# A change to a kernel

A Trainium2 kernel in raw Bass. Each change is traced through the code before it is run; then its result is given, and at the end why.

## The inputs

From the reference program:

~~~python
kernel_name = 'mk_seq_postln_d1_jaxref_r8_e93d8a'
~~~

The reference program's inputs, by name, type and shape:

~~~text
L0_attn_x: float32 [2, 2048, 128]
L0_attn_W_in: float32 [128, 512]
L0_attn_conv_w: float32 [256, 1, 4]
L0_attn_conv_b: float32 [256]
L0_attn_W_x: float32 [256, 33]
L0_attn_A_log: float32 [256, 16]
L0_attn_D_param: float32 [256]
L0_attn_dt_bias: float32 [256]
L0_attn_W_out: float32 [256, 128]
L0_ffn_w_gate: float32 [352, 128]
L0_ffn_w_up: float32 [352, 128]
L0_ffn_w_down: float32 [128, 352]
~~~

## The kernel

This version passes the check below.

~~~python
from contextlib import ExitStack
import concourse.bass as bass
from concourse import mybir
F32 = mybir.dt.float32
BF16 = mybir.dt.bfloat16
I32 = mybir.dt.int32
ALU = mybir.AluOpType
ACT = mybir.ActivationFunctionType
AX_X = mybir.AxisListType.X
P = 128
T = 512
TT = T // P
DM = 128
NH = 2
DI = NH * P
NS = 16
NTAP = 4
HALO = NTAP - 1
FI = 352
FJ = -(-FI // P)
FP = FJ * P
QB = 16
XBLK = TT * DM // QB
HBLK = TT * FI // QB
WCOLS = 2 * FP + FI
EPS = 1e-5
EXPONENT = 0x7F800000
HALF_BIT = 0x00400000
MAGIC = float(2 ** 22)
SHRINK = 1.0 + 2.0 ** -22
N_DECAY, N_DRIVE, N_H, N_CROW, N_PROD = 4, 4, 4, 4, 4
VEC_STATES = (13, 15)
PAIRED = (2, 8)
LOOK = 2
LAG = 2
WARM_UP = 18
WARM_UP_MORE = 5
HID_STEPS = (1, 2, 3, 4, 5, 6, 7, 10)
HID_PLACES = ((3, 0), (3, 1), (3, 2), (4, 0), (4, 1), (4, 2), (5, 0), (8, 0))
X1_PLACES = ((10, 2), (10, 2), (10, 2), (10, 2), (11, 0), (11, 1), (11, 2), (12, 2))
WEIGHT_PLACES = ((5, 0), (5, 1), (5, 2), (6, 0), (6, 2), (7, 0), (7, 2), (8, 0), (8, 2), (9, 2))
NORM1_PLACES = ((6, 1), (6, 2), (7, 0))
NORM2_PLACES = ((12, 2), (12, 2), (12, 2))
KEEP_LAG = 3
class Chunk:
    def __init__(self, block, side):
        self.block, self.side = block, side
        self.i = block * 2 + side
    def next(self):
        return Chunk(self.block, 1) if self.side == 0 else Chunk(self.block + 1, 0)
    def prev(self):
        return Chunk(self.block - 1, 1) if self.side == 0 else Chunk(self.block, 0)
def is_chunk(c, i):
    return isinstance(c.i, int) and c.i == i
def due(count):
    return not isinstance(count, int) or count > 0
def mamba_ffn_program(nc, x, W_in, conv_w, conv_b, W_x, A_log, D_param, dt_bias, W_out,
                      w_gate, w_up, w_down, eye, selector, out):
    n_seq, seq_len, _ = x.shape
    n_chunks = n_seq * seq_len // T
    assert n_seq == 2 and seq_len % T == 0 and n_chunks % 2 == 0
    ctx = ExitStack()
    with ctx:
        def sb(name, shape, dt=F32):
            return ctx.enter_context(nc.sbuf_tensor(name, shape, dt))
        def bank(name):
            return ctx.enter_context(nc.psum_tensor(name, [P, T], F32))
        def sem(name):
            return ctx.enter_context(nc.semaphore(name))
        ident = sb("ident", [P, P])
        sel = sb("sel", [3 * 2 * NS, 2 * NS, P], BF16)
        w_in = sb("w_in", [P, 2 * DI])
        taps_bc = sb("taps_bc", [P, DI, NTAP])
        w_conv = sb("w_conv", [P, NTAP, DI])
        conv_bias = sb("conv_bias", [P, NH])
        w_x = sb("w_x", [P, NH, 2 * NS + 1])
        w_dt = sb("w_dt", [P, NH, P])
        a_neg = sb("a_neg", [P, NH, NS])
        d_skip = sb("d_skip", [P, NH])
        dt_b = sb("dt_b", [P, NH])
        w_out = sb("w_out", [P, NH, DM])
        gate_t = sb("gate_t", [P, FP])
        up_t = sb("up_t", [P, FP])
        down_t = sb("down_t", [P, FJ, DM])
        zeros = sb("zeros", [P, T], BF16)
        minus_half = sb("minus_half", [P, TT])
        eps = sb("eps", [P, TT])
        minus_one = sb("minus_one", [P, TT])
        x_rows = sb("x_rows", [P, 2, TT, DM])
        x_t = sb("x_t", [P, 2, HALO + T])
        xc = sb("xc", [P, 2, NH, T])
        silu_z = sb("silu_z", [P, 2, NH, T])
        bc_rest = sb("bc_rest", [2 * NS, T])
        bc_mid = sb("bc_mid", [2 * NS, T], BF16)
        bc_parts = sb("bc_parts", [3 * 2 * NS, 2, T], BF16)
        dt_in = sb("dt_in", [P, NH, T])
        dt_e = sb("dt_e", [P, NH, T])
        dt = sb("dt", [P, 2, NH, T])
        u = sb("u", [P, 2, NH, T])
        decay = sb("decay", [P, N_DECAY, NH, T])
        drive = sb("drive", [P, N_DRIVE, NH, T])
        h = sb("h", [P, N_H, NH, T])
        c_row = sb("c_row", [P, N_CROW, T])
        prod = sb("prod", [P, N_PROD, NH, T])
        state = sb("state", [P, 2, NH, NS])
        y_gated = sb("y_gated", [P, NH, T])
        x_res = sb("x_res", [P, TT, DM])
        s1_rows = sb("s1_rows", [P, TT, DM])
        s2_rows = sb("s2_rows", [P, TT, DM])
        stats = sb("stats", [P, TT, 6])
        wait_carrier = sb("wait_carrier", [P, 1])
        mean_var = sb("mean_var", [P, 2, TT, 2])
        minus_mean = sb("minus_mean", [P, 2, TT])
        rstd = sb("rstd", [P, 2, TT])
        shift = sb("shift", [P, 2, TT])
        x1 = sb("x1", [P, 2, TT, DM])
        q_scale = sb("q_scale", [P, HBLK])
        q_inv = sb("q_inv", [P, HBLK])
        q_n = sb("q_n", [P, TT * FI])
        q_m = sb("q_m", [P, TT * FI])
        x1_q = sb("x1_q", [P, TT, DM])
        x1_qt = sb("x1_qt", [P, T])
        gate = sb("gate", [P, TT, FI])
        hid = sb("hid", [P, TT, FI])
        w_raw = gate[:, :, :].rearrange("p t f -> p (t f)")[:, 0:WCOLS]
        w_quant = hid[:, :, :].rearrange("p t f -> p (t f)")[:, 0:3 * FP]
        hid_q = sb("hid_q", [P, TT, FP])
        hid_qt = sb("hid_qt", [P, FJ, T])
        out_rows = sb("out_rows", [P, TT, DM])
        b_bank = [bank(f"b_bank{i}") for i in range(2)]
        c_bank = bank("c_bank")
        y_bank = [bank(f"y_bank{i}") for i in range(NH)]
        w_bank = [bank(f"w_bank{i}") for i in range(3)]
        loaded = sem("loaded")
        loaded_ffn = sem("loaded_ffn")
        zeros_ready = sem("zeros_ready")
        ws_pool = sem("ws_pool")
        ws_vec = sem("ws_vec")
        ws_act = sem("ws_act")
        ws_pe = sem("ws_pe")
        x_in = [sem(f"x_in{i}") for i in range(2)]
        x_turned = sem("x_turned")
        halo_moved = sem("halo_moved")
        xt_ready = sem("xt_ready")
        conv_done = sem("conv_done")
        xc_ready = sem("xc_ready")
        z_done = sem("z_done")
        z_ready = sem("z_ready")
        bc_done = sem("bc_done")
        bc_hi = sem("bc_hi")
        bc_r1 = sem("bc_r1")
        bc_mi = sem("bc_mi")
        bc_ready = sem("bc_ready")
        r_done = sem("r_done")
        v_ready = sem("v_ready")
        sp_abs = sem("sp_abs")
        sp_exp = sem("sp_exp")
        sp_ln = sem("sp_ln")
        dt_ready = sem("dt_ready")
        u_ready = sem("u_ready")
        b_rep = sem("b_rep")
        c_rep = sem("c_rep")
        c_ready = sem("c_ready")
        decay_ready = sem("decay_ready")
        drive_ready = sem("drive_ready")
        h_ready = sem("h_ready")
        state_kept = sem("state_kept")
        pool_prod = sem("pool_prod")
        vec_prod = sem("vec_prod")
        paired = sem("paired")
        summed = sem("summed")
        skip_ready = sem("skip_ready")
        y_out = sem("y_out")
        y_ready = sem("y_ready")
        xr_in = sem("xr_in")
        o_done = sem("o_done")
        res1 = sem("res1")
        bn1 = sem("bn1")
        mv1 = sem("mv1")
        var1 = sem("var1")
        mean1 = sem("mean1")
        rstd1 = sem("rstd1")
        shift1 = sem("shift1")
        x1_ready = sem("x1_ready")
        qx = sem("qx")
        qx_turned = sem("qx_turned")
        qxt_ready = sem("qxt_ready")
        gate_done = sem("gate_done")
        up_done = sem("up_done")
        gate_ready = sem("gate_ready")
        hid_ready = sem("hid_ready")
        qh = sem("qh")
        qh_turned = sem("qh_turned")
        qht_ready = sem("qht_ready")
        down_done = sem("down_done")
        res2 = sem("res2")
        bn2 = sem("bn2")
        mv2 = sem("mv2")
        var2 = sem("var2")
        mean2 = sem("mean2")
        rstd2 = sem("rstd2")
        shift2 = sem("shift2")
        rows_ready = sem("rows_ready")
        stored = sem("stored")
        def steps(c, s):
            return c.i * NS + (s + 1)
        def by_vector(c, s):
            return is_chunk(c, n_chunks - 1) and s in VEC_STATES
        def pool_prods(c, s):
            return c.i * NS + sum(not by_vector(c, t) for t in range(s + 1))
        def vec_prods(c, s):
            return sum(by_vector(c, t) for t in range(s + 1))
        def pairs(c, s):
            return c.i * len(PAIRED) + sum(t <= s for t in PAIRED)
        def back(c, s, n):
            s -= n
            while s < 0:
                c, s = c.prev(), s + NS
            if isinstance(c.i, int) and c.i < 0:
                return None
            return c, s
        def ahead(c, s, n):
            s += n
            while s >= NS:
                c, s = c.next(), s - NS
            return c, s
        up_bank = (w_bank[1], w_bank[2], w_bank[0], w_bank[1])
        gate_bank = (w_bank[0], w_bank[1], w_bank[2], w_bank[0])
        turn_qh_bank = (w_bank[2],) * FJ
        conv_bank = z_bank = (w_bank[0], w_bank[1])
        bc_bank, r_bank, turn_x_bank, turn_qx_bank = w_bank[0], w_bank[1], w_bank[2], w_bank[2]
        out_bank, down_bank = w_bank[2], w_bank[0]
        last_turn_qh_bank = (b_bank[0], b_bank[1], c_bank)
        last_down_bank = y_bank[1]
        def run(eng, body, tail):
            half = n_chunks // 2
            body(Chunk(-1, 1), True, False, False, False)
            body(Chunk(0, 0), True, True, False, False)
            body(Chunk(0, 1), True, True, True, False)
            body(Chunk(1, 0), True, True, True, True)
            with eng.Fori(1, half - 1, 1) as j:
                body(Chunk(j, 1), True, True, True, True)
                body(Chunk(j + 1, 0), True, True, True, True)
            body(Chunk(half - 1, 1), False, True, True, True)
            tail(Chunk(half - 1, 1), Chunk(half - 1, 0))
        n_loads, n_loads_ffn = 8, 7
        block = ctx.enter_context(nc.Block())
        @block.sync
        def _(sp):
            def load(dst, src, slow=False, to=loaded):
                sp.dma_start(dst, src, allow_slow_non_contiguous=slow).then_inc(to, 16)
            def load_rows(k):
                if due(k.i - 1):
                    sp.wait_ge(x_turned, k.i - 1)
                sp.dma_start(x_rows[:, k.side], rows_of(x, k)).then_inc(x_in[k.side], 16)
            def store(k):
                sp.wait_ge(rows_ready, k.i + 1)
                sp.dma_start(rows_of(out, k), out_rows[:, :, :]).then_inc(stored, 16)
            def rows_of(t, k):
                return t[k.side, bass.ds(k.block * T, T), :].rearrange("(t p) d -> p t d", p=P)
            load_rows(Chunk(0, 0))
            load(ident[:, :], eye)
            load(taps_bc[:, :, :], conv_w.rearrange("d o k -> o d k").broadcast_to([P, DI, NTAP]))
            load(w_in[:, :], W_in)
            load(conv_bias[:, :], conv_b.rearrange("(h p) -> p h", p=P), slow=True)
            load(w_x[:, :, :], W_x.rearrange("(h p) n -> p h n", p=P))
            load(dt_b[:, :], dt_bias.rearrange("(h p) -> p h", p=P), slow=True)
            load(a_neg[:, :, :], A_log.rearrange("(h p) n -> p h n", p=P))
            load(sel[:, :, :], selector)
            load_rows(Chunk(0, 1))
            load(d_skip[:, :], D_param.rearrange("(h p) -> p h", p=P), slow=True, to=loaded_ffn)
            load(w_out[:, :, :], W_out.rearrange("(h p) n -> p h n", p=P), to=loaded_ffn)
            load(w_raw[:, 2 * FP:WCOLS], w_down, to=loaded_ffn)
            sp.wait_ge(ws_pool, 5)
            full = FI // P * P
            for n, w in enumerate((w_gate, w_up)):
                load(w_raw[:, n * FP:n * FP + full].rearrange("p (j d) -> p j d", d=DM),
                     w[0:full, :].rearrange("(j p) d -> p j d", p=P), to=loaded_ffn)
                load(w_raw[0:FI - full, n * FP + full:(n + 1) * FP], w[full:FI, :], to=loaded_ffn)
            def body(c, A, B, C, D):
                n, m, q = c.next(), c.prev(), c.prev().prev()
                if A and due(n.i - 1):
                    load_rows(n)
                if C:
                    if due(m.i):
                        sp.wait_ge(res1, m.i)
                    sp.dma_start(x_res[:, :, :], rows_of(x, m)).then_inc(xr_in, 16)
                if D and not is_chunk(q, 0):
                    store(q.prev())
            def tail(m, q):
                sp.wait_ge(res1, m.i)
                sp.dma_start(x_res[:, :, :], rows_of(x, m)).then_inc(xr_in, 16)
                store(q.prev())
                store(q)
                store(m)
            run(sp, body, tail)
            sp.wait_ge(stored, 16 * (n_chunks + 1))
        @block.tensor
        def _(pe):
            mm, turn = nc.tensor.matmul, nc.tensor.transpose
            def warm_up(n_products):
                for _ in range(n_products):
                    mm(w_bank[0][:, :], zeros[:, 0:P], zeros[:, :], start=True, stop=True)
            pe.wait_ge(zeros_ready, 1)
            warm_up(WARM_UP)
            pe.wait_ge(loaded, 16 * n_loads)
            def turn_weights():
                pe.wait_ge(ws_vec, SETUP_Q)
                pe.wait_ge(xt_ready, 2)
                pe.wait_ge(v_ready, 2)
                pe.wait_ge(bc_r1, 2)
                for n in range(3):
                    for j in range(FJ):
                        last = turn(w_bank[n][:, j * P:(j + 1) * P],
                                    w_quant[:, (n * FJ + j) * P:(n * FJ + j + 1) * P], ident[:, :])
                    last.then_inc(ws_pe, 1)
            def turn_x(k):
                if due(k.i):
                    pe.wait_ge(xt_ready, k.i)
                if due(k.i - 2):
                    pe.wait_ge(hid_ready, (k.i - 3) * TT + 2)
                pe.wait_ge(x_in[k.side], (k.block + 1) * 16)
                for t in range(TT):
                    last = turn(turn_x_bank[:, t * P:(t + 1) * P], x_rows[:, k.side, t], ident[:, :])
                last.then_inc(x_turned, 1)
            def conv(k, half, first):
                if first == 0 and due(k.i):
                    if half == 0:
                        pe.wait_ge(bc_r1, k.i)
                    else:
                        pe.wait_ge(v_ready, k.i)
                if first == 0 and due(k.i - 2):
                    pe.wait_ge(hid_ready, (k.i - 3) * TT + 3 + half)
                pe.wait_ge(xt_ready, k.i + 1)
                if is_chunk(k, 0) and half == 0 and first == 0:
                    pe.wait_ge(ws_vec, SETUP_0)
                for tap in range(first, first + 2):
                    last = mm(conv_bank[half][:, :], w_conv[:, tap, half * P:(half + 1) * P],
                              x_t[:, k.side, tap:tap + T], start=tap == 0, stop=tap == NTAP - 1)
                if first + 2 == NTAP:
                    last.then_inc(conv_done, 1)
            def z(k, half):
                pe.wait_ge(xc_ready, k.i * NH + half + 1)
                mm(z_bank[half][:, :], w_in[:, DI + half * P:DI + (half + 1) * P], x_t[:, k.side, HALO:HALO + T],
                   start=True, stop=True).then_inc(z_done, 1)
            def bc(k):
                pe.wait_ge(xc_ready, (k.i + 1) * NH)
                pe.wait_ge(z_ready, k.i * NH + 1)
                for half in range(NH):
                    last = mm(bc_bank[0:2 * NS, :], w_x[:, half, 0:2 * NS], xc[:, k.side, half],
                              start=half == 0, stop=half == NH - 1)
                last.then_inc(bc_done, 1)
            def r(k):
                pe.wait_ge(xc_ready, (k.i + 1) * NH)
                pe.wait_ge(z_ready, (k.i + 1) * NH)
                if is_chunk(k, 0):
                    pe.wait_ge(ws_pool, 1)
                for half in range(NH):
                    last = mm(r_bank[:, :], w_dt[:, half], xc[:, k.side, half], start=half == 0, stop=half == NH - 1)
                last.then_inc(r_done, 1)
            def rows(c, s):
                if s == 0:
                    pe.wait_ge(bc_ready, c.i + 1)
                if p := back(c, s, 2):
                    pe.wait_ge(drive_ready, steps(*p))
                mm(b_bank[s % 2][:, :], sel[:, s], bc_parts[:, c.side], start=True, stop=True).then_inc(b_rep, 1)
                if p := back(c, s, 1):
                    pe.wait_ge(c_ready, steps(*p))
                mm(c_bank[:, :], sel[:, NS + s], bc_parts[:, c.side], start=True, stop=True).then_inc(c_rep, 1)
            def add(c, s):
                if s + 1 in PAIRED:
                    return
                if s == 0 and due(c.i):
                    pe.wait_ge(y_out, c.i)
                if s in PAIRED:
                    pe.wait_ge(paired, pairs(c, s))
                elif by_vector(c, s):
                    pe.wait_ge(vec_prod, vec_prods(c, s))
                else:
                    pe.wait_ge(pool_prod, pool_prods(c, s))
                for half in range(NH):
                    last = mm(y_bank[half][:, :], ident[:, :], prod[:, ring_of["prod"](c, s), half],
                              start=s == 0, stop=s == NS - 1)
                last.then_inc(summed, 2 if s in PAIRED else 1)
            def add_skip(c):
                pe.wait_ge(skip_ready, c.i + 1)
                for half in range(NH):
                    mm(y_bank[half][:, :], ident[:, :], y_gated[:, half], start=False, stop=False)
            def out_proj(m, A):
                if A:
                    pe.wait_ge(xt_ready, m.i + 3)
                elif due(m.i):
                    pe.wait_ge(hid_ready, (m.i - 1) * TT + 2)
                pe.wait_ge(y_ready, m.i + 1)
                for t in range(TT):
                    for half in range(NH):
                        last = mm(out_bank[:, t * P:(t + 1) * P], y_gated[:, half, t * P:(t + 1) * P],
                                  w_out[:, half], start=half == 0, stop=half == NH - 1)
                last.then_inc(o_done, 1)
            def turn_qx(m, B):
                if B and due(m.i):
                    pe.wait_ge(qht_ready, m.i * FJ)
                pe.wait_ge(qx, (m.i + 1) * QSTEPS)
                for t in range(TT):
                    last = turn(turn_qx_bank[:, t * P:(t + 1) * P], x1_q[:, t], ident[:, :])
                last.then_inc(qx_turned, 1)
            def gate_proj(m, t):
                mm(gate_bank[t][:, 0:FI], x1_qt[:, t * P:(t + 1) * P], gate_t[:, 0:FI],
                   start=True, stop=True).then_inc(gate_done, 1)
            def up_proj(m, t):
                mm(up_bank[t][:, 0:FI], x1_qt[:, t * P:(t + 1) * P], up_t[:, 0:FI],
                   start=True, stop=True).then_inc(up_done, 1)
            def gate_0_1_2(m, A, B):
                if not B:
                    pe.wait_ge(hid_ready, m.i * TT)
                elif due(m.i):
                    pe.wait_ge(res2, m.i)
                else:
                    pe.wait_ge(bc_r1, m.i + 3)
                if A:
                    pe.wait_ge(v_ready, m.i + 3)
                elif B:
                    pe.wait_ge(hid_ready, m.i * TT)
                pe.wait_ge(qxt_ready, m.i + 1)
                gate_proj(m, 0)
                gate_proj(m, 1)
                gate_proj(m, 2)
            def gate_3_up_0_1(q):
                pe.wait_ge(gate_ready, q.i * TT + 1)
                gate_proj(q, 3)
                pe.wait_ge(gate_ready, q.i * TT + 2)
                up_proj(q, 0)
                pe.wait_ge(gate_ready, q.i * TT + 3)
                up_proj(q, 1)
            def up_2_3(q):
                pe.wait_ge(gate_ready, q.i * TT + 4)
                up_proj(q, 2)
                pe.wait_ge(hid_ready, q.i * TT + 1)
                up_proj(q, 3)
            def turn_qh(q, j, B):
                if B:
                    if j == 0:
                        pe.wait_ge(res1, q.i + 2)
                    else:
                        pe.wait_ge(qht_ready, q.i * FJ + j)
                elif j == 0:
                    pe.wait_ge(drive_ready, n_chunks * NS)
                    pe.wait_ge(c_ready, n_chunks * NS)
                    pe.wait_ge(qht_ready, q.i * FJ)
                pe.wait_ge(qh, (q.i + 1) * QSTEPS)
                bank = (turn_qh_bank if B else last_turn_qh_bank)[j]
                for t in range(TT):
                    last = turn(bank[:, t * P:(t + 1) * P], hid_q[:, t, j * P:(j + 1) * P], ident[:, :])
                last.then_inc(qh_turned, 1)
            def down(q, A, B):
                if A:
                    pe.wait_ge(bc_r1, q.i + 4)
                if not B:
                    pe.wait_ge(y_out, n_chunks)
                    pe.wait_ge(res2, q.i)
                pe.wait_ge(qht_ready, (q.i + 1) * FJ)
                bank = down_bank if B else last_down_bank
                for t in range(TT):
                    for j in range(FJ):
                        last = mm(bank[:, t * P:(t + 1) * P], hid_qt[:, j, t * P:(t + 1) * P], down_t[:, j],
                                  start=j == 0, stop=j == FJ - 1)
                last.then_inc(down_done, 1)
            def body(c, A, B, C, D):
                n, m, q = c.next(), c.prev(), c.prev().prev()
                for s in range(NS):
                    if B:
                        if s == 0 and is_chunk(c, 0):
                            for first in range(LOOK):
                                rows(c, first)
                        if s + LOOK < NS or A:
                            rows(*ahead(c, s, LOOK))
                    if D and s == 0: gate_3_up_0_1(q)
                    if D and s == 1: up_2_3(q)
                    if s == 0 and is_chunk(c, 1): turn_weights()
                    if s == 1 and is_chunk(c, 1):
                        pe.wait_ge(ws_act, 2 + 3)
                    if A and s == 2: turn_x(n)
                    if A and not B and s == 2: warm_up(WARM_UP_MORE)
                    if A and s == 3: conv(n, 0, 0)
                    if A and s == 4: conv(n, 0, 2)
                    if C and s == 5: out_proj(m, A)
                    if A and s == 6: conv(n, 1, 0)
                    if A and s == 7: conv(n, 1, 2)
                    if A and s == 8:
                        z(n, 0)
                        z(n, 1)
                    if A and s == 9: bc(n)
                    if A and s == 10: r(n)
                    if D and s == 8: turn_qh(q, 0, B)
                    if D and s == 9: turn_qh(q, 1, B)
                    if D and s == 10: turn_qh(q, 2, B)
                    if D and s == 11: down(q, A, B)
                    if C and s == 13: turn_qx(m, B)
                    if C and s == 15: gate_0_1_2(m, A, B)
                    if B and s == 14: add_skip(c)
                    p = back(c, s, LAG)
                    if p and B:
                        add(*p)
            def tail(m, q):
                for s in range(NS - LAG, NS):
                    add(m, s)
                gate_3_up_0_1(q)
                up_2_3(q)
                out_proj(m, False)
                turn_qx(m, False)
                gate_0_1_2(m, False, False)
                gate_3_up_0_1(m)
                up_2_3(m)
                for k in (q, m):
                    for j in range(FJ):
                        turn_qh(k, j, False)
                    down(k, False, False)
            run(pe, body, tail)
        @block.scalar
        def _(act):
            fn = nc.scalar.activation
            act.wait_ge(loaded, 16 * n_loads)
            fn(a_neg[:, :, :], a_neg[:, :, :], ACT.Exp).then_inc(ws_act, 1)
            act.wait_ge(ws_act, 1)
            nc.scalar.mul(a_neg[:, :, :], a_neg[:, :, :], -1.0).then_inc(ws_act, 1)
            act.wait_ge(ws_act, 2)
            act.wait_ge(ws_vec, 3)
            def keep_weights():
                act.wait_ge(ws_pe, 3)
                nc.scalar.copy(gate_t[:, :], w_bank[0][:, 0:FP]).then_inc(ws_act, 1)
                nc.scalar.copy(up_t[:, :], w_bank[1][:, 0:FP]).then_inc(ws_act, 1)
                nc.scalar.copy(down_t[:, :, :],
                               w_bank[2][:, 0:FP].rearrange("p (j d) -> p j d", d=DM)).then_inc(ws_act, 1)
            def keep_x(k):
                if due((k.i - 1) * NH):
                    act.wait_ge(conv_done, (k.i - 1) * NH)
                if due((k.i - 1) * NH):
                    act.wait_ge(z_done, (k.i - 1) * NH)
                if due(k.i - 1):
                    act.wait_ge(xt_ready, k.i - 1)
                nc.scalar.copy(x_t[:, k.side, 0:HALO], x_t[:, k.side, T:T + HALO]).then_inc(halo_moved, 1)
                act.wait_ge(halo_moved, k.i + 1)
                act.wait_ge(x_turned, k.i + 1)
                nc.scalar.copy(x_t[:, k.side, HALO:HALO + T], turn_x_bank[:, :]).then_inc(xt_ready, 1)
            def silu_x(k, half):
                act.wait_ge(conv_done, k.i * NH + half + 1)
                if due(k.i - 1):
                    act.wait_ge(skip_ready, k.i - 1)
                    act.wait_ge(u_ready, k.i - 1)
                fn(xc[:, k.side, half], conv_bank[half][:, :], ACT.Silu,
                   bias=conv_bias[:, half:half + 1]).then_inc(xc_ready, 1)
            def silu_of_z(k, half):
                act.wait_ge(z_done, k.i * NH + half + 1)
                if due(k.i - 1):
                    act.wait_ge(y_ready, k.i - 1)
                fn(silu_z[:, k.side, half], z_bank[half][:, :], ACT.Silu).then_inc(z_ready, 1)
            def first_part(k):
                act.wait_ge(bc_done, k.i + 1)
                if not (isinstance(k.i, int) and k.i < 2):
                    if due((k.i - 1) * NS):
                        act.wait_ge(c_rep, (k.i - 1) * NS)
                    if due((k.i - 1) * NS):
                        act.wait_ge(b_rep, (k.i - 1) * NS)
                nc.scalar.copy(bc_parts[0:2 * NS, k.side], bc_bank[0:2 * NS, :]).then_inc(bc_hi, 1)
            def dt_raw(k):
                act.wait_ge(r_done, k.i + 1)
                if due(k.i):
                    act.wait_ge(dt_ready, k.i)
                for half in range(NH):
                    last = fn(dt_in[:, half], r_bank[:, :], ACT.Identity, bias=dt_b[:, half:half + 1])
                last.then_inc(v_ready, 1)
            def second_part(k):
                act.wait_ge(bc_r1, k.i + 1)
                if due(k.i):
                    act.wait_ge(bc_ready, k.i)
                nc.scalar.copy(bc_mid[:, :], bc_rest[:, :]).then_inc(bc_mi, 1)
                nc.scalar.copy(bc_parts[2 * NS:4 * NS, k.side], bc_rest[:, :]).then_inc(bc_mi, 1)
            def softplus(k):
                act.wait_ge(v_ready, k.i + 1)
                fn(dt_e[:, :, :], dt_in[:, :, :], ACT.Abs).then_inc(sp_abs, 1)
                act.wait_ge(sp_abs, k.i + 1)
                fn(dt_e[:, :, :], dt_e[:, :, :], ACT.Exp, scale=-1.0).then_inc(sp_exp, 1)
                act.wait_ge(sp_exp, k.i + 1)
                fn(dt_e[:, :, :], dt_e[:, :, :], ACT.Ln, bias=1.0).then_inc(sp_ln, 1)
            def step(c, s):
                if s == 0:
                    act.wait_ge(dt_ready, c.i + 1)
                if p := back(c, s, N_DECAY):
                    act.wait_ge(h_ready, steps(*p))
                for half in range(NH):
                    last = fn(decay[:, ring_of["decay"](c, s), half], dt[:, c.side, half], ACT.Exp,
                              scale=a_neg[:, half, s:s + 1])
                last.then_inc(decay_ready, 1)
                act.wait_ge(c_rep, steps(c, s))
                if p := back(c, s, N_CROW):
                    if by_vector(*p):
                        act.wait_ge(vec_prod, vec_prods(*p))
                    else:
                        act.wait_ge(pool_prod, pool_prods(*p))
                nc.scalar.copy(c_row[:, ring_of["c_row"](c, s)], c_bank[:, :]).then_inc(c_ready, 1)
            def keep_state(c, s):
                act.wait_ge(h_ready, steps(c, s))
                nc.scalar.copy(state[:, c.side, :, s], h[:, ring_of["h"](c, s), :, T - 1]).then_inc(state_kept, 1)
            def skip(c):
                if due(c.i):
                    act.wait_ge(o_done, c.i)
                for half in range(NH):
                    last = fn(y_gated[:, half], xc[:, c.side, half], ACT.Identity, scale=d_skip[:, half:half + 1])
                last.then_inc(skip_ready, 1)
            def y_from_psum(m):
                act.wait_ge(summed, (m.i + 1) * NS)
                for half in range(NH):
                    last = nc.scalar.copy(y_gated[:, half], y_bank[half][:, :])
                last.then_inc(y_out, 1)
            def silu_gate(m, t):
                act.wait_ge(gate_done, m.i * TT + t + 1)
                if due(m.i * TT):
                    act.wait_ge(hid_ready, m.i * TT)
                fn(gate[:, t], gate_bank[t][:, 0:FI], ACT.Silu).then_inc(gate_ready, 1)
            def keep_qx(m):
                act.wait_ge(qx_turned, m.i + 1)
                if due(m.i * TT):
                    act.wait_ge(up_done, m.i * TT)
                nc.scalar.copy(x1_qt[:, :], turn_qx_bank[:, :]).then_inc(qxt_ready, 1)
            def norm(k, which, rows, dst, shift_sem, free, free_count, done):
                act.wait_ge(shift_sem, k.i + 1)
                if due(free_count):
                    act.wait_ge(free, free_count)
                for t in range(TT):
                    last = fn(dst[:, t], rows[:, t], ACT.Identity, scale=rstd[:, which, t:t + 1],
                              bias=shift[:, which, t:t + 1])
                last.then_inc(done, 1)
            def norm1(k):
                norm(k, 0, s1_rows, x1[:, k.side], shift1, res2, k.i - 1, x1_ready)
            def norm2(k):
                norm(k, 1, s2_rows, out_rows, shift2, stored, (k.i + 1) * 16, rows_ready)
            def keep_qh(q, j, B):
                act.wait_ge(qh_turned, q.i * FJ + j + 1)
                if due(q.i):
                    act.wait_ge(down_done, q.i)
                nc.scalar.copy(hid_qt[:, j], (turn_qh_bank if B else last_turn_qh_bank)[j][:, :]).then_inc(qht_ready, 1)
            def exp_tables():
                nc.scalar.preload_act_table_set("natural_log_exp_and_others")
            exp_tables()
            def body(c, A, B, C, D):
                n, m, q = c.next(), c.prev(), c.prev().prev()
                for s in range(NS):
                    if B:
                        step(c, s)
                        if p := back(c, s, KEEP_LAG):
                            keep_state(*p)
                    if D and s == 1:
                        for t in range(TT):
                            silu_gate(q, t)
                        exp_tables()
                    if D and not is_chunk(q, 0) and s == 2: norm2(q.prev())
                    if C and s == 4: y_from_psum(m)
                    if B and s == 13: skip(c)
                    if s == 2 and is_chunk(c, 1): keep_weights()
                    if A and s == 4: keep_x(n)
                    if A and s == 9:
                        silu_x(n, 0)
                        silu_x(n, 1)
                        silu_of_z(n, 0)
                        silu_of_z(n, 1)
                        exp_tables()
                    if C and s == 10: norm1(m)
                    if D and s == 10: keep_qh(q, 0, B)
                    if A and s == 11:
                        first_part(n)
                    if D and s == 12: keep_qh(q, 2, B)
                    if A and s == 12:
                        dt_raw(n)
                        if not B:
                            second_part(n)
                        softplus(n)
                    if D and s == 11: keep_qh(q, 1, B)
                    if A and B and s == 13: second_part(n)
                    if C and s == 15: keep_qx(m)
            def tail(m, q):
                for t in range(TT):
                    silu_gate(q, t)
                norm2(q.prev())
                y_from_psum(m)
                norm1(m)
                keep_qx(m)
                for t in range(TT):
                    silu_gate(m, t)
                for k in (q, m):
                    for j in range(FJ):
                        keep_qh(k, j, False)
                    norm2(k)
            run(act, body, tail)
        @block.vector
        def _(vec):
            V = nc.vector
            def quantise(step, q, base, src, blocks, dst, spread_n, buffers=(q_n, q_m, q_scale, q_inv)):
                width = blocks * QB
                n_, m_ = buffers[0][:, 0:width], buffers[1][:, 0:width]
                scale, inv = buffers[2][:, 0:blocks], buffers[3][:, 0:blocks]
                by_block = lambda t: t.rearrange("p (b k) -> p b k", k=QB)
                if step > 1:
                    vec.wait_ge(q, base + step - 1)
                if step == 1:
                    V.tensor_reduce(scale, by_block(src), AX_X, ALU.max, apply_absolute_value=True).then_inc(q, 1)
                if step == 2:
                    V.tensor_scalar(scale, scale, 1.0 / 6.0, 1e-12, ALU.mult, ALU.max).then_inc(q, 1)
                if step == 3:
                    V.tensor_scalar(inv, scale, SHRINK, None, ALU.mult).then_inc(q, 1)
                if step == 4:
                    V.reciprocal(inv, inv).then_inc(q, 1)
                if step == 5:
                    V.tensor_tensor(by_block(n_), by_block(src), inv.unsqueeze(2).broadcast_to([P, blocks, QB]),
                                    ALU.mult).then_inc(q, 1)
                if step == 6:
                    V.tensor_scalar(m_.bitcast(I32), n_.bitcast(I32), EXPONENT, HALF_BIT,
                                    ALU.bitwise_and, ALU.bitwise_or).then_inc(q, 1)
                if step == 7:
                    V.tensor_scalar(m_, m_, 1.5, MAGIC, ALU.max, ALU.mult).then_inc(q, 1)
                if step == 8:
                    V.tensor_tensor(n_, n_, m_, ALU.add).then_inc(q, 1)
                if step == 9:
                    V.tensor_tensor(n_, n_, m_, ALU.subtract).then_inc(q, 1)
                if step == 10:
                    V.tensor_tensor(dst, spread_n(n_), shape_scale(scale, blocks, spread_n), ALU.mult).then_inc(q, 1)
            def shape_scale(t, blocks, shape):
                return t[:, 0:blocks].unsqueeze(2).broadcast_to([P, blocks, QB]) if shape is by_blocks else \
                    t[:, 0:blocks].rearrange("p (t b) -> p t b", t=TT).unsqueeze(3).broadcast_to(
                        [P, TT, blocks // TT, QB])
            def by_blocks(t):
                return t.rearrange("p (b k) -> p b k", k=QB)
            def by_tiles(t):
                return t.rearrange("p (t b k) -> p t b k", t=TT, k=QB)
            V.memset(state[:, :, :, :], 0.0).then_inc(ws_vec, 1)
            V.memset(x_t[:, :, T:T + HALO], 0.0).then_inc(ws_vec, 1)
            V.memset(hid_q[:, :, :], 0.0).then_inc(ws_vec, 1)
            vec.wait_ge(loaded, 16 * n_loads)
            for tap in range(NTAP):
                last = V.tensor_tensor(w_conv[:, tap], w_in[:, 0:DI], taps_bc[:, :, tap], ALU.mult)
            last.then_inc(ws_vec, 1)
            assert SETUP_0 == 4
            def quantise_weights(step):
                if step == 1:
                    vec.wait_ge(loaded_ffn, 16 * n_loads_ffn)
                if step == 10:
                    vec.wait_ge(ws_pool, 6)
                quantise(step, ws_vec, SETUP_0, w_raw[:, :], WCOLS // QB, by_blocks(w_quant[:, 0:WCOLS]), by_blocks)
            def quantise_x1(step, m, D, last=False):
                if step == 1:
                    if last:
                        vec.wait_ge(summed, n_chunks * NS)
                    elif D:
                        vec.wait_ge(qh, m.i * QSTEPS)
                    else:
                        vec.wait_ge(ws_vec, SETUP_Q)
                    vec.wait_ge(x1_ready, m.i + 1)
                if step == 10 and due(m.i):
                    vec.wait_ge(qx_turned, m.i)
                quantise(step, qx, m.i * QSTEPS, x1[:, m.side].rearrange("p t d -> p (t d)"), XBLK,
                         by_blocks(x1_q[:, :, :].rearrange("p t d -> p (t d)")), by_blocks,
                         tuple(prod[:, b % N_PROD, b // N_PROD] for b in range(4)) if last else
                         (q_n, q_m, q_scale, q_inv))
            def quantise_hid(step, q, last=False):
                if step == 1 and last:
                    vec.wait_ge(qh, q.i * QSTEPS)
                if step == 1:
                    vec.wait_ge(qx, (q.i + 1) * QSTEPS)
                    vec.wait_ge(hid_ready, (q.i + 1) * TT)
                if step == 10 and due(q.i):
                    vec.wait_ge(qh_turned, q.i * FJ)
                quantise(step, qh, q.i * QSTEPS, hid[:, :, :].rearrange("p t f -> p (t f)"), HBLK,
                         hid_q[:, :, 0:FI].rearrange("p t (b k) -> p t b k", k=QB), by_tiles)
            def drive_step(c, s):
                if s == 0:
                    vec.wait_ge(u_ready, c.i + 1)
                vec.wait_ge(b_rep, steps(c, s))
                if p := back(c, s, N_DRIVE):
                    vec.wait_ge(h_ready, steps(*p))
                row = b_bank[s % 2][:, :].unsqueeze(1).broadcast_to([P, NH, T])
                V.tensor_tensor(drive[:, ring_of["drive"](c, s)], u[:, c.side], row, ALU.mult).then_inc(drive_ready, 1)
            def scan_step(c, s, half):
                if half == 0:
                    vec.wait_ge(decay_ready, steps(c, s))
                    vec.wait_ge(drive_ready, steps(c, s))
                if half == 0 and (p := back(c, s, N_H)):
                    if by_vector(*p):
                        vec.wait_ge(vec_prod, vec_prods(*p))
                    else:
                        vec.wait_ge(pool_prod, pool_prods(*p))
                    vec.wait_ge(state_kept, steps(*p))
                last = V.tensor_tensor_scan(h[:, ring_of["h"](c, s), half], decay[:, ring_of["decay"](c, s), half],
                                            drive[:, ring_of["drive"](c, s), half],
                                            state[:, c.side, half, s:s + 1], ALU.mult, ALU.add)
                if half == NH - 1:
                    last.then_inc(h_ready, 1)
            def weigh(c, s):
                vec.wait_ge(c_ready, steps(c, s))
                vec.wait_ge(h_ready, steps(c, s))
                if p := back(c, s, N_PROD):
                    vec.wait_ge(summed, steps(*p))
                row = c_row[:, ring_of["c_row"](c, s)].unsqueeze(1).broadcast_to([P, NH, T])
                V.tensor_tensor(prod[:, ring_of["prod"](c, s)], h[:, ring_of["h"](c, s)], row,
                                ALU.mult).then_inc(vec_prod, 1)
            def bc_rest1(k):
                vec.wait_ge(bc_done, k.i + 1)
                vec.wait_ge(bc_hi, k.i + 1)
                if due(k.i * 2):
                    vec.wait_ge(bc_mi, k.i * 2)
                V.tensor_tensor(bc_rest[:, :], bc_bank[0:2 * NS, :], bc_parts[0:2 * NS, k.side],
                                ALU.subtract).then_inc(bc_r1, 1)
            def third_part(k):
                vec.wait_ge(bc_mi, (k.i + 1) * 2)
                V.tensor_tensor(bc_parts[4 * NS:6 * NS, k.side], bc_rest[:, :], bc_mid[:, :],
                                ALU.subtract).then_inc(bc_ready, 1)
            def softplus(k):
                vec.wait_ge(sp_ln, k.i + 1)
                if due(k.i - 1):
                    vec.wait_ge(decay_ready, (k.i - 1) * NS)
                V.scalar_tensor_tensor(dt[:, k.side], dt_in[:, :, :], 0.0, dt_e[:, :, :], ALU.max,
                                       ALU.add).then_inc(dt_ready, 1)
            def dt_times_x(k):
                vec.wait_ge(dt_ready, k.i + 1)
                vec.wait_ge(xc_ready, (k.i + 1) * NH)
                V.tensor_tensor(u[:, k.side], dt[:, k.side], xc[:, k.side], ALU.mult).then_inc(u_ready, 1)
            def gate_y(m):
                vec.wait_ge(y_out, m.i + 1)
                vec.wait_ge(z_ready, (m.i + 1) * NH)
                V.tensor_tensor(y_gated[:, :, :], y_gated[:, :, :], silu_z[:, m.side], ALU.mult).then_inc(y_ready, 1)
            def add_rows(k, bank, done, other, rows, rows_read, res):
                vec.wait_ge(done, k.i + 1)
                if due(k.i):
                    vec.wait_ge(rows_read, k.i)
                V.tensor_tensor(rows[:, :, :], bank[:, :].rearrange("p (t d) -> p t d", d=DM),
                                other, ALU.add).then_inc(res, 1)
            def row_stats(k, rows, res, bn):
                vec.wait_ge(res, k.i + 1)
                for t in range(TT):
                    V.bn_stats(stats[:, t], rows[:, t]).then_inc(bn, 1)
            def mean_and_variance(k, which, bn, mv):
                vec.wait_ge(bn, (k.i + 1) * TT)
                V.memset(wait_carrier[:, :], 0.0)
                for t in range(TT):
                    V.bn_aggr(mean_var[:, which, t], stats[:, t]).then_inc(mv, 1)
            def norm1_stats(m, part):
                if part == 0:
                    vec.wait_ge(xr_in, (m.i + 1) * 16)
                    add_rows(m, out_bank, o_done, x_res[:, :, :], s1_rows, x1_ready, res1)
                if part == 1: row_stats(m, s1_rows, res1, bn1)
                if part == 2: mean_and_variance(m, 0, bn1, mv1)
            def norm2_stats(q, part, B):
                if part == 0:
                    add_rows(q, down_bank if B else last_down_bank, down_done, x1[:, q.side], s2_rows, rows_ready, res2)
                if part == 1: row_stats(q, s2_rows, res2, bn2)
                if part == 2: mean_and_variance(q, 1, bn2, mv2)
            def hidden(m, t):
                vec.wait_ge(up_done, m.i * TT + t + 1)
                vec.wait_ge(gate_ready, m.i * TT + t + 1)
                V.tensor_tensor(hid[:, t], gate[:, t], up_bank[t][:, 0:FI], ALU.mult).then_inc(hid_ready, 1)
            def between(c, A, C, D, s, place):
                n, m, q = c.next(), c.prev(), c.prev().prev()
                at = (s, place)
                if D:
                    if at == (1, 2):
                        hidden(q, 0)
                        hidden(q, 1)
                    if at == (2, 2):
                        hidden(q, 2)
                        hidden(q, 3)
                    for step, where in enumerate(HID_PLACES):
                        if at == where: quantise_hid(HID_STEPS[step], q)
                if is_chunk(c, 0):
                    for step, where in enumerate(WEIGHT_PLACES):
                        if at == where: quantise_weights(step + 1)
                if C:
                    for part, where in enumerate(NORM1_PLACES):
                        if at == where: norm1_stats(m, part)
                    for step, where in enumerate(X1_PLACES):
                        if at == where: quantise_x1(HID_STEPS[step], m, D)
                if A:
                    if at == (11, 1): bc_rest1(n)
                    if at == (12, 1): softplus(n)
                    if at == (13, 1): third_part(n)
                if D:
                    for part, where in enumerate(NORM2_PLACES):
                        if at == where: norm2_stats(q, part, True)
            def body(c, A, B, C, D):
                if not B:
                    bc_rest1(c.next())
                    third_part(c.next())
                    softplus(c.next())
                    dt_times_x(c.next())
                    return
                if is_chunk(c, 0):
                    drive_step(c, 0)
                for s in range(NS):
                    if s + 1 < NS or A:
                        drive_step(*ahead(c, s, 1))
                    between(c, A, C, D, s, 0)
                    scan_step(c, s, 0)
                    between(c, A, C, D, s, 1)
                    scan_step(c, s, 1)
                    if by_vector(c, s):
                        weigh(c, s)
                    between(c, A, C, D, s, 2)
            def tail(m, q):
                gate_y(m)
                for t in range(TT):
                    hidden(q, t)
                quantise_hid(1, q)
                for part in range(3):
                    norm1_stats(m, part)
                for step in range(2, 8):
                    quantise_hid(step, q)
                for step in range(1, QSTEPS + 1):
                    quantise_x1(step, m, True, last=True)
                quantise_hid(10, q)
                for t in range(TT):
                    hidden(m, t)
                for step in range(1, 6):
                    quantise_hid(step, m, last=True)
                for part in range(3):
                    norm2_stats(q, part, False)
                for step in range(6, QSTEPS + 1):
                    quantise_hid(step, m)
                for part in range(3):
                    norm2_stats(m, part, False)
            run(vec, body, tail)
        @block.gpsimd
        def _(pool):
            G = nc.gpsimd
            G.memset(zeros[:, :], 0.0).then_inc(zeros_ready, 1)
            pool.wait_ge(loaded, 16 * n_loads)
            for half in range(NH):
                last = G.tensor_copy(w_dt[:, half], w_x[:, half, 2 * NS:2 * NS + 1].broadcast_to([P, P]))
            last.then_inc(ws_pool, 1)
            G.memset(minus_half[:, :], -0.5).then_inc(ws_pool, 1)
            G.memset(minus_one[:, :], -1.0).then_inc(ws_pool, 1)
            G.memset(out_rows[:, :, :], 0.0).then_inc(stored, 16)
            G.memset(eps[:, :], EPS).then_inc(ws_pool, 1)
            G.memset(w_raw[:, 0:2 * FP], 0.0).then_inc(ws_pool, 1)
            G.memset(w_quant[:, WCOLS:], 0.0).then_inc(ws_pool, 1)
            def weigh(c, s):
                pool.wait_ge(c_ready, steps(c, s))
                pool.wait_ge(h_ready, steps(c, s))
                if p := back(c, s, N_PROD):
                    pool.wait_ge(summed, steps(*p))
                row = c_row[:, ring_of["c_row"](c, s)].unsqueeze(1).broadcast_to([P, NH, T])
                G.tensor_tensor(prod[:, ring_of["prod"](c, s)], h[:, ring_of["h"](c, s)], row,
                                ALU.mult).then_inc(pool_prod, 1)
            def pair(c, s):
                pool.wait_ge(pool_prod, pool_prods(c, s))
                total = prod[:, ring_of["prod"](c, s)]
                G.tensor_tensor(total, total, prod[:, ring_of["prod"](c, s - 1)], ALU.add).then_inc(paired, 1)
            def inverse_deviation(k, which, mv, var, mean, rstd_sem, shift_sem, normed):
                if due(k.i):
                    pool.wait_ge(normed, k.i)
                pool.wait_ge(mv, (k.i + 1) * TT)
                G.tensor_tensor(rstd[:, which], mean_var[:, which, :, 1], eps[:, :], ALU.add).then_inc(var, 1)
                G.tensor_tensor(minus_mean[:, which], mean_var[:, which, :, 0], minus_one[:, :],
                                ALU.mult).then_inc(mean, 1)
                pool.wait_ge(var, k.i + 1)
                G.tensor_tensor(rstd[:, which], rstd[:, which], minus_half[:, :], ALU.pow).then_inc(rstd_sem, 1)
                pool.wait_ge(rstd_sem, k.i + 1)
                pool.wait_ge(mean, k.i + 1)
                G.tensor_tensor(shift[:, which], minus_mean[:, which], rstd[:, which], ALU.mult).then_inc(shift_sem, 1)
            def round_up(q, base, blocks):
                n_, m_ = q_n[:, 0:blocks * QB], q_m[:, 0:blocks * QB]
                pool.wait_ge(q, base + 7)
                G.tensor_tensor(n_, n_, m_, ALU.add).then_inc(q, 1)
            def round_down(q, base, blocks):
                n_, m_ = q_n[:, 0:blocks * QB], q_m[:, 0:blocks * QB]
                pool.wait_ge(q, base + 8)
                G.tensor_tensor(n_, n_, m_, ALU.subtract).then_inc(q, 1)
            pool.wait_ge(ws_pool, 6)
            def dt_times_x(k):
                pool.wait_ge(dt_ready, k.i + 1)
                pool.wait_ge(xc_ready, (k.i + 1) * NH)
                if due(k.i - 1):
                    pool.wait_ge(drive_ready, (k.i - 1) * NS)
                G.tensor_tensor(u[:, k.side], dt[:, k.side], xc[:, k.side], ALU.mult).then_inc(u_ready, 1)
            def gate_y(m):
                pool.wait_ge(y_out, m.i + 1)
                pool.wait_ge(z_ready, (m.i + 1) * NH)
                G.tensor_tensor(y_gated[:, :, :], y_gated[:, :, :], silu_z[:, m.side], ALU.mult).then_inc(y_ready, 1)
            def body(c, A, B, C, D):
                n, m, q = c.next(), c.prev(), c.prev().prev()
                for s in range(NS):
                    if B and not by_vector(c, s):
                        weigh(c, s)
                    if B and s in PAIRED:
                        pair(c, s)
                    if C and s == 2: gate_y(m)
                    if B and D and s == 4: round_up(qh, q.i * QSTEPS, HBLK)
                    if B and D and s == 5: round_down(qh, q.i * QSTEPS, HBLK)
                    if C and s == 6: inverse_deviation(m, 0, mv1, var1, mean1, rstd1, shift1, x1_ready)
                    if B and C and s == 10:
                        round_up(qx, m.i * QSTEPS, XBLK)
                        round_down(qx, m.i * QSTEPS, XBLK)
                    if D and s == 12: inverse_deviation(q, 1, mv2, var2, mean2, rstd2, shift2, rows_ready)
                    if A and B and s == 12: dt_times_x(n)
            def tail(m, q):
                inverse_deviation(m, 0, mv1, var1, mean1, rstd1, shift1, x1_ready)
                round_up(qh, q.i * QSTEPS, HBLK)
                round_down(qh, q.i * QSTEPS, HBLK)
                inverse_deviation(q, 1, mv2, var2, mean2, rstd2, shift2, rows_ready)
                inverse_deviation(m, 1, mv2, var2, mean2, rstd2, shift2, rows_ready)
            run(pool, body, tail)
QSTEPS = 10
SETUP_0 = 4
SETUP_Q = SETUP_0 + QSTEPS
RINGS = {"decay": N_DECAY, "drive": N_DRIVE, "h": N_H, "c_row": N_CROW, "prod": N_PROD}
ring_of = {name: (lambda c, s, n=n: s % n) for name, n in RINGS.items()}
_INS = ["L0_attn_x", "L0_attn_W_in", "L0_attn_conv_w", "L0_attn_conv_b", "L0_attn_W_x", "L0_attn_A_log",
        "L0_attn_D_param", "L0_attn_dt_bias", "L0_attn_W_out", "L0_ffn_w_gate", "L0_ffn_w_up", "L0_ffn_w_down"]
def kernel(**inputs):
    import ml_dtypes
    import numpy as np
    from concourse import bacc
    from concourse.bass_utils import run_bass_kernel_spmd
    nc = bacc.Bacc("TRN2", target_bir_lowering=False, num_devices=1)
    arrays, args = {}, []
    def give(name, a):
        arrays[name] = np.ascontiguousarray(a)
        args.append(nc.dram_tensor(name, a.shape, mybir.dt.from_np(a.dtype), kind="ExternalInput").ap())
    for name in _INS:
        give(f"in_{name}", np.asarray(inputs[name]))
    rows = 2 * NS
    give("eye", np.eye(P, dtype=np.float32))
    pick = np.tile(np.eye(rows, dtype=np.float32), (3, 1))
    give("selector", np.repeat(pick[:, :, None], P, axis=2).astype(ml_dtypes.bfloat16))
    shape = inputs["L0_attn_x"].shape
    out = nc.dram_tensor("out", shape, F32, kind="ExternalOutput").ap()
    mamba_ffn_program(nc, *args, out)
    r = run_bass_kernel_spmd(nc, [arrays], core_ids=[0])
    return r.results[0]["out"]
~~~

## The check

Each version is built for the chip and then run in the instruction-level simulator with its race detector on. The run must end, and the outputs must be finite and agree with the reference within bounds. A version can fail by a data race, a semaphore race, a deadlock, NaN or inf, wrong values, a read of memory that it has not written, or a refusal by the build. The simulator fills memory that was never written with NaN and refuses most reads of bytes that still belong to an earlier tile.

## Change 1, to the kernel above

~~~diff
--- before.py
+++ after.py
@@ -654,8 +654,8 @@
                             silu_gate(q, t)
                         exp_tables()
                     if D and not is_chunk(q, 0) and s == 2: norm2(q.prev())
-                    if C and s == 4: y_from_psum(m)
-                    if B and s == 13: skip(c)
+                    if C and s == 3: y_from_psum(m)
+                    if B and s == 7: skip(c)
                     if s == 2 and is_chunk(c, 1): keep_weights()
                     if A and s == 4: keep_x(n)
                     if A and s == 9:
~~~

### Trace

1. The diff has two hunks, both in the scalar body.
 - `y_from_psum(m)` moves from s 4 to s 3. It touches `y_bank`, `y_gated`, and the semaphores `summed` and `y_out`.
 - `skip(c)` moves from s 13 to s 7. It reads `xc` and `d_skip`, writes `y_gated`, waits on `o_done` and increments `skip_ready`.

2. Can `y_from_psum` at s 3 block the scalar queue for ever? It needs `summed >= (m.i + 1) * NS`. For c.i = 1 that is 16, met when `add(m,15)` runs on the tensor queue at s 1. Ahead of it there, `rows(c,3)` needs `c_ready` for (c,2), which scalar step 2 gives. `up_2_3` needs the four `silu_gate` results of s 1 and the first `hidden` at (1,2). In chunk 1, `pe.wait_ge(ws_act, 2 + 3)` needs `keep_weights` at s 2, still ahead of s 3. `add(m,15)` also needs the GpSimd product of (m,15), queued in the previous body. In a middle chunk 5 the numbers are `summed >= 80` and the same edges. No cycle.

3. Does the earlier copy clash over `y_gated`? Its previous reader is `add_skip(m)`, queued before `add(m,15)`. The Trainium skill (TensorE) has matmuls starting and completing in program order, so the `summed` value covers that read. `add(c,0)` with `start` waits for `y_out >= c.i`, which closes the bank reuse.

4. Can `skip(c)` at s 7 deadlock on `o_done >= c.i`? `out_proj(m)` is on the tensor queue at s 5. It waits for `xt_ready >= m.i + 3`, from `keep_x(n)` at scalar s 4, and for `y_ready >= m.i + 1`, from `gate_y(m)` at GpSimd s 2, which follows `y_out` at scalar s 3. `rows(c,7)` before it needs `c_ready` (c,6) and `drive_ready` (c,5); the former is scalar step 6. `add(c,2)` at tensor s 4 needs `pair(c,2)`, queued before `gate_y`. All of this precedes scalar s 7, so no cycle. In the last body A is false; `out_proj` then waits for `hid_ready` (m.i - 1) * 4 + 2, produced at (1,2) or before.

5. Is `y_gated` free when `skip` writes it at s 7? `gate_y(m)` was awaited by `out_proj`, whose last matmul increments `o_done`. The next reader, `add_skip(c)` at s 14, waits for `skip_ready >= c.i + 1`. Closed.

6. `skip` also reads `d_skip` through `scale=d_skip[:, half:half + 1]`. What orders that read after its load? The load is `load(d_skip[:, :], ..., to=loaded_ffn)`. The scalar queue waits for `loaded`, never `loaded_ffn`. The only wait is on the vector queue: `vec.wait_ge(loaded_ffn, 16 * n_loads_ffn)` in `quantise_weights(1)`, at place (5, 0) of chunk 0, which comes before `scan_step(c, 5, 0)`. So the first evidence is `h_ready >= 6`, or `drive_ready >= 7` + 1 from `drive_step(c,7)`, queued in s 6.

7. What has the scalar queue observed before `skip(0)` at s 7? `step(0,7)` waits for `h_ready` of (0,3), value 4. `keep_state(0,4)` waits for `h_ready >= 5`. Its `c_rep >= 8` comes from `rows(0,7)`, which needs `drive_ready >= 6`, that is `drive_step(0,5)`, queued in vector s 4. `c_row` reuse needs `pool_prod` of (0,3). Every one lies before the vector wait at (5, 0). `back(c, s, KEEP_LAG)` at s 7 gives 4, one short of the scan at 5.

8. Could another wait cover it? `keep_x(1)` at s 4 waits for `x_turned`, which follows `x_in[1]`; that load was issued before `d_skip`'s, and the Trainium skill (DMA) says DMAs on one queue do not complete in order anyway. In chunk 0 `due(c.i)` is false, so `skip` has no `o_done` wait. Nothing orders the read after the DMA write. At s 13 the old position had `keep_state(0,10)`, `h_ready >= 11`, which did cover it.

9. Later chunks: by then `h_ready` is well past 6, so `d_skip` is ordered. `xc` reuse is still guarded by `skip_ready` in `silu_x`.

10. Weighing: the moves keep progress and the `y_gated` order, but in chunk 0 the `d_skip` read loses its only transitive order behind the load. The missing edge holds on every schedule; whether the bytes have in fact landed is a matter of timing, so stale or NaN data is only possible, while the unordered access is certain. The forecast is a data race between the `d_skip` DMA and the scalar read.

Verdict before the run: it fails with a data race (chance of passing: 5 in 100).

### Result

The version failed with a data race.

~~~text
RaceCondition: Single-core race (core 0)
READ(d_skip) without proper synchronization with prior op WRITE(d_skip) that updates loaded_ffn to 16, but this READ only waited on loaded_ffn >= 0. The prior op is SDMA packets on HWDGE queue of SP (qSPDynamicHW) engines 0,1,2,3,4,5,6,7,8,9,10,11,12,13,14,15 (#10 on engine 0).
Prior Instruction I-62 :  SP DMACopy out=[dt.float32@d_skip_set:[[2, 128], [1, 2], [1, 1]]] in=[dt.float32@in_L0_attn_D_param_set:[[1, 128], [128, 2], [1, 1]]] queue=qSPDynamicHW mode=Copy oob_is_err=True cce_op=AluOpType.bypass single_packet=False ant_dge_precooked=True  update:S[loaded_ffn]+=16
Current Instruction I-1734 : ACT Activation out=[dt.float32@y_gated_set:[[1024, 128], [1, 512]]] in=[dt.float32@xc_set:[[2048, 128], [1, 512]], 0, dt.float32@d_skip_set:[[2, 128], [1, 1]], 0] func=ActivationFunctionType.Identity 
~~~

## Trying a fix

Steps 6 to 8 of the trace found this: I-62 is the `d_skip` load that brings `loaded_ffn` to 16, and I-1734 is `skip(0)`'s activation, moved to s 7, with `loaded_ffn >= 0`. The repair needs the full count of 112, since 16 could mix several loads' increments.

~~~diff
--- before.py
+++ after.py
@@ -603,4 +603,6 @@
                 nc.scalar.copy(state[:, c.side, :, s], h[:, ring_of["h"](c, s), :, T - 1]).then_inc(state_kept, 1)
             def skip(c):
+                if is_chunk(c, 0):
+                    act.wait_ge(loaded_ffn, 16 * n_loads_ffn)
                 if due(c.i):
                     act.wait_ge(o_done, c.i)
~~~

Seven loads increment `loaded_ffn`, so 112 covers `d_skip` on every engine, and later skips follow on the same queue. The new risk is a deadlock, but the last four loads need only `ws_pool >= 5`, which GpSimd's setup gives after `loaded`, and the vector queue already waits for 112 at (5, 0). Both moves stay; the order on `y_gated`, `xc` and `y_bank` holds through `summed`, `o_done`, `skip_ready`, `u_ready`, `y_ready` and `y_out`. A hidden second fault looks unlikely. Chance of passing: 93 in 100.

The patched version passed the check.

The run confirms that the wait for 112 orders the `d_skip` read behind its load and that both moves run without deadlock in the simulator; the patched version was not run on a chip. The patch cures the fault and keeps both moves. `skip(0)` also waits for the six other loads that share `loaded_ffn`, as it did at s 13 through `h_ready >= 11`. A semaphore used by the `d_skip` load alone would narrow that wait.

## Why change 1 failed

The deciding rule, from the Trainium skill on DMA, is that only the full semaphore count shows that data has landed. Before the change, `keep_state(0,10)` ran ahead of `skip(0)` at s 13, and its `h_ready >= 11` lay behind the vector queue's full wait on the loads. The missing order is real on a chip: `skip` could use old bytes. The load is issued early, so wrong values there may be rare; not run.

The trace in hindsight. The forecast was right. Steps 6 to 8 decided it: they found the lone `loaded_ffn` wait, counted `h_ready >= 5` against the needed 6, and excluded `x_turned` and `o_done` as cover. Step 1 is wrong in one detail that did not affect the forecast: the printed diff has a single hunk with two moved lines, not two hunks. The patched version keeps the copy at s 3 and `skip` at s 7 and passes, so in the simulator the deadlock and `y_gated` doubts of steps 2 to 5 are settled as harmless. Whether old bytes would actually be read, left open in step 10, is not shown by the run.

To carry over. When an instruction moves earlier on its queue, list every operand it reads, constants loaded by DMA included, and recount in the first trip which wait on that queue still implies the load's full semaphore count.
